# Reordered schedule of the 30-step FFN scan: new chunk groups, placement of the hardware loop, attention-tail plan and residual finals

A Trainium2 kernel in raw Bass, reviewed for correctness before it was run.

## The reference

~~~python
import numpy as np
import jax
import jax.numpy as jnp
def _softmax(x, axis=-1):
    return jax.nn.softmax(x, axis=axis)
def _gelu(x):
    return jax.nn.gelu(x, approximate=True)
def _silu(x):
    return jax.nn.silu(x)
def _sigmoid(x):
    return jax.nn.sigmoid(x)
def _layernorm(x, axis=-1, eps=1e-05):
    m = jnp.mean(x, axis=axis, keepdims=True)
    v = jnp.var(x, axis=axis, keepdims=True)
    return (x - m) / jnp.sqrt(v + eps)
def _scatter_add(tgt, idx, src, axis=0):
    return tgt.at[idx].add(src)
def _segment_sum(src, seg, n):
    return jax.ops.segment_sum(src, seg, n)
kernel_name = 'mk_gnn_ffn_d1_gnn_r8_624727'
def setup_inputs(seed: int=0):
    np.random.seed(seed)
    _w = jnp.asarray
    def _rec_inputs():
        import jax
        import jax.numpy as jnp
        _gk = jax.random.key(seed)
        x = -0.0003713 + 1 * jax.random.normal(jax.random.fold_in(_gk, 1), (6250, 256), jnp.float32)
        _s = jax.random.randint(jax.random.fold_in(_gk, 2), (100000,), 0, 6250, jnp.int32)
        _d = jax.random.randint(jax.random.fold_in(_gk, 3), (100000,), 0, 6250, jnp.int32)
        _loop = jnp.arange(6250, dtype=jnp.int32)
        src = jnp.concatenate([_s, _d, _loop])
        dst = jnp.concatenate([_d, _s, _loop])
        _o = jnp.argsort(dst, stable=True)
        src = src[_o]
        dst = dst[_o]
        return (x, src, dst)
    x, src, dst = _rec_inputs()
    def _L0_gnn_setup():
        import jax, jax.numpy as jnp
        import numpy as np
        N = 6250
        E = 100000
        IN_DIM = 256
        HID = 64
        HEADS = 4
        NEG_SLOPE = 0.2
        def _gat_forward(x, edge_index, W, att_src, att_dst, bias):
            n = x.shape[0]
            h = (x @ W).reshape(n, HEADS, HID)
            a_src = jnp.einsum('nhf,hf->nh', h, att_src)
            a_dst = jnp.einsum('nhf,hf->nh', h, att_dst)
            loop = jnp.arange(n, dtype=edge_index.dtype)
            src = jnp.concatenate([edge_index[0], loop])
            dst = jnp.concatenate([edge_index[1], loop])
            e = jax.nn.leaky_relu(a_src[src] + a_dst[dst], NEG_SLOPE)
            m = jax.ops.segment_max(e, dst, num_segments=n)
            num = jnp.exp(e - m[dst])
            denom = jax.ops.segment_sum(num, dst, num_segments=n)
            alpha = num / denom[dst]
            msg = alpha[:, :, None] * h[src]
            out = jax.ops.segment_sum(msg, dst, num_segments=n)
            out = out.reshape(n, HEADS * HID) + bias
            return jax.nn.relu(out)
        key = jax.random.key(seed)
        k1, k2, k3, k4, k5, k6 = jax.random.split(key, 6)
        x = jax.random.normal(k1, (N, IN_DIM), dtype=jnp.float32)
        edge_index = jax.random.randint(k2, (2, E), 0, N, dtype=jnp.int64)
        W = jax.random.normal(k3, (IN_DIM, HEADS * HID), dtype=jnp.float32) / np.sqrt(IN_DIM)
        att_src = jax.random.normal(k4, (HEADS, HID), dtype=jnp.float32) / np.sqrt(HID)
        att_dst = jax.random.normal(k5, (HEADS, HID), dtype=jnp.float32) / np.sqrt(HID)
        bias = jnp.zeros((HEADS * HID,), dtype=jnp.float32)
        return {'x': x, 'edge_index': edge_index, 'W': W, 'att_src': att_src, 'att_dst': att_dst, 'bias': bias}
    _L0_gnn_all = _L0_gnn_setup()
    _L0_gnn_in = {k: v for k, v in _L0_gnn_all.items() if k in ('W', 'att_src', 'att_dst', 'bias')}
    del _L0_gnn_all
    def _L0_ffn_setup():
        import jax, jax.numpy as jnp
        import numpy as np
        C = 256
        EPS = 1e-05
        N_ITERS = 30
        def _layernorm(x, w, bias):
            mu = jnp.mean(x, axis=-1, keepdims=True)
            var = jnp.mean(jnp.square(x - mu), axis=-1, keepdims=True)
            return (x - mu) * jax.lax.rsqrt(var + EPS) * w + bias
        key = jax.random.key(seed)
        kx, kw, kb, klw, klb = jax.random.split(key, 5)
        x = jax.random.normal(kx, (8, 256, C), dtype=jnp.float32)
        bound = 1.0 / np.sqrt(C)
        W = jax.random.uniform(kw, (C, C), minval=-bound, maxval=bound, dtype=jnp.float32)
        b = jax.random.uniform(kb, (C,), minval=-bound, maxval=bound, dtype=jnp.float32)
        ln_w = jnp.ones((C,), dtype=jnp.float32)
        ln_b = jnp.zeros((C,), dtype=jnp.float32)
        return {'x': x, 'ln_w': ln_w, 'ln_b': ln_b, 'W': W, 'b': b}
    _L0_ffn_all = _L0_ffn_setup()
    _L0_ffn_in = {k: v for k, v in _L0_ffn_all.items() if k in ('ln_w', 'ln_b', 'W', 'b')}
    del _L0_ffn_all
    return {'x': x, 'src': src, 'dst': dst, 'L0_gnn_W': _L0_gnn_in['W'], 'L0_gnn_att_src': _L0_gnn_in['att_src'], 'L0_gnn_att_dst': _L0_gnn_in['att_dst'], 'L0_gnn_bias': _L0_gnn_in['bias'], 'L0_ffn_ln_w': _L0_ffn_in['ln_w'], 'L0_ffn_ln_b': _L0_ffn_in['ln_b'], 'L0_ffn_W': _L0_ffn_in['W'], 'L0_ffn_b': _L0_ffn_in['b']}
def reference(x, src, dst, L0_gnn_W, L0_gnn_att_src, L0_gnn_att_dst, L0_gnn_bias, L0_ffn_ln_w, L0_ffn_ln_b, L0_ffn_W, L0_ffn_b):
    import jax
    import jax.numpy as jnp
    def _L0_gnn_ref(x, edge_index, W, att_src, att_dst, bias):
        import jax, jax.numpy as jnp
        import numpy as np
        N = 6250
        E = 100000
        IN_DIM = 256
        HID = 64
        HEADS = 4
        NEG_SLOPE = 0.2
        def _gat_forward(x, edge_index, W, att_src, att_dst, bias):
            n = x.shape[0]
            h = (x @ W).reshape(n, HEADS, HID)
            a_src = jnp.einsum('nhf,hf->nh', h, att_src)
            a_dst = jnp.einsum('nhf,hf->nh', h, att_dst)
            loop = jnp.arange(n, dtype=edge_index.dtype)
            src = jnp.concatenate([edge_index[0], loop])
            dst = jnp.concatenate([edge_index[1], loop])
            e = jax.nn.leaky_relu(a_src[src] + a_dst[dst], NEG_SLOPE)
            m = jax.ops.segment_max(e, dst, num_segments=n)
            num = jnp.exp(e - m[dst])
            denom = jax.ops.segment_sum(num, dst, num_segments=n)
            alpha = num / denom[dst]
            msg = alpha[:, :, None] * h[src]
            out = jax.ops.segment_sum(msg, dst, num_segments=n)
            out = out.reshape(n, HEADS * HID) + bias
            return jax.nn.relu(out)
        return _gat_forward(x, edge_index, W, att_src, att_dst, bias)
    def _L0_ffn_ref(x, ln_w, ln_b, W, b):
        import jax, jax.numpy as jnp
        import numpy as np
        C = 256
        EPS = 1e-05
        N_ITERS = 30
        def _layernorm(x, w, bias):
            mu = jnp.mean(x, axis=-1, keepdims=True)
            var = jnp.mean(jnp.square(x - mu), axis=-1, keepdims=True)
            return (x - mu) * jax.lax.rsqrt(var + EPS) * w + bias
        def step(h, _):
            h = h + 0.01 * jnp.tanh(h)
            h = h * jax.nn.sigmoid(h)
            h = _layernorm(h, ln_w, ln_b)
            h = jnp.einsum('bsc,dc->bsd', h, W) + b
            return (h, None)
        x, _ = jax.lax.scan(step, x, None, length=N_ITERS)
        return x
    edge_index = jnp.stack([src, dst])
    x = x + _L0_gnn_ref(_layernorm(x, axis=-1), edge_index, L0_gnn_W, L0_gnn_att_src, L0_gnn_att_dst, L0_gnn_bias)
    x = x + _L0_ffn_ref(_layernorm(x, axis=-1)[None], L0_ffn_ln_w, L0_ffn_ln_b, L0_ffn_W, L0_ffn_b)[0]
    return x
_drawn_inputs = setup_inputs
def setup_inputs(seed=0):
    import zlib
    import numpy as np
    out = dict(_drawn_inputs(seed))
    spreads = {'L0_gnn_bias': (0.0, 0.1), 'L0_ffn_ln_w': (1.0, 0.2), 'L0_ffn_ln_b': (0.0, 0.1)}
    factors = {}
    for name, (base, spread) in spreads.items():
        noise = np.random.default_rng([zlib.crc32(name.encode()), seed]).standard_normal(out[name].shape)
        drawn = base * np.exp(spread * noise) if base else spread * noise
        out[name] = jnp.asarray(drawn.astype(out[name].dtype))
    for name, factor in factors.items():
        out[name] = (out[name] * factor).astype(out[name].dtype)
    return out
~~~

## The kernel before

This version passed the check below.

Parts that the change does not touch are left out, as marked.

~~~python
import itertools
import concourse.bass as bass
from concourse import mybir
from contextlib import ExitStack
F32 = mybir.dt.float32
I32 = mybir.dt.int32
I16 = mybir.dt.int16
U32 = mybir.dt.uint32
BF16 = mybir.dt.bfloat16
ALU = mybir.AluOpType
ACT = mybir.ActivationFunctionType
AX = mybir.AxisListType
N, C, H, HID = 6250, 256, 4, 64
E_IN = 206250
P = 128
NT = -(-N // P)
NODES = P * NT
FULL = N // NT
REST = N - FULL * NT
assert FULL == P - 1
HR = HID + 1
SUMS = H * HR
ROW = SUMS + H
T = 13
STEPS = 124
CW = T * STEPS
EPAD = P * CW
E_LAST = E_IN - (P - 1) * CW
assert 0 < E_LAST <= CW
R = 4
TURNS = STEPS // R
assert TURNS * R == STEPS
L = T + 1
FLY = 6
LATE = STEPS - 5
SB = 403
NSB = EPAD // SB
assert NSB * SB == EPAD and NSB == 4 * P and CW == 4 * SB
NS = NT + 1
BATCH = [0, 2, 5, *range(10, NS + 1, 5)]
assert BATCH[-1] == NS
RL = 14
QT = 7
NQ = NT // QT
assert NQ * QT == NT
NEG = -1.0e30
SLOPE = 0.2
EPS = 1e-5
PAD_DST = 8191
ITERS = 30
CH = 2
NC = -(-NT // CH)
SHORT = NT - (NC - 1) * CH
U = 5
assert NC % U == 0 and CH == 2 and SHORT == 1
NA = 2 * U
NB = NC - NA
JOIN = 7
LAG = 9
LOOP = LAG + 1
ALL = ITERS * NC
SECOND = list(range(NA, NC))
ORDER = (list(range(JOIN)) * LAG + list(range(NA)) * (ITERS - LAG) + (SECOND + list(range(JOIN, NA))) * LAG + SECOND)
ALL_U = len(ORDER)
assert ALL_U + (ITERS - LOOP) * NB == ALL and ALL_U % U == NB % U == NA % U == 0
SEEN = {}
FORMER = []
for q, j in enumerate(ORDER):
    FORMER.append(SEEN.get(j))
    SEEN[j] = q
ROUND = JOIN * LAG + NA * (ITERS - LAG)
FT = [0, 4, 8, 14, 21, 28, 35, 42, NT]
NF = len(FT) - 1
FRONT = 3
assert FT[FRONT] == CH * JOIN
OWN_ACT = [2, 2, 3]
assert all(b - a == QT for a, b in zip(FT[FRONT:], FT[FRONT + 1:]))
class Plan:
    def __init__(self, fetch, pace, below, share, norm, scale, own, add, step, mean, root, ready, every):
        n = QT
        self.at = dict(fetch=(fetch, pace, n), below=(below, 1, 1), share=(share, 1, 1), norm=(norm, 1, 1),
                       scale=(scale, step, n), own=(own, step, n), add=(add, step, n), both=(add + 1, step, n),
                       spread=(add + 2, step, n), mean=(mean, 1, 1), root=(root, 1, 1), ready=(ready, every, n))
PLANS = {FRONT: Plan(5, 2, 18, 26, 27, 28, 35, 36, 2, 51, 57, 60, 1)}
for b in range(FRONT + 1, NF):
    q = 19 + 49 * (b - FRONT - 1)
    PLANS[b] = Plan(q, 6, q + 46, q + 54, q + 55, q + 56, q + 63, q + 64, 5, q + 98, q + 106, q + 109, 2)
def due(q, stage):
    for b, plan in PLANS.items():
        first, every, count = plan.at[stage]
        i = q - first
        if 0 <= i < every * count and i % every == 0:
            return b, i // every
    return None
HS = 100.0
class Chain:
    def __init__(self, eng, sem):
        self.eng, self.sem, self.base, self.n, self.reg = eng, sem, 0, 0, 0
    def add(self, ins):
        self.n += 1
        return ins.then_inc(self.sem, 1)
    def mark(self):
        return self.base + self.n
    def wait(self, mark=None):
        self.eng.wait_ge(self.sem, self.reg + (self.mark() if mark is None else mark))
def turns(eng, count, body, chain=None, written=1):
    for i in range(written):
        start = chain.n if chain else 0
        body(i)
    if written == count:
        return
    if chain:
        per = chain.n - start
        chain.base, chain.n = chain.base + chain.n, 0
    with eng.Fori(written, count) as i:
        if chain:
            chain.reg = (i - written) * per
        body(i)
    if chain:
        assert chain.n == per
        chain.base, chain.n, chain.reg = chain.base + per * (count - written), 0, 0
def back(i, u, lag, ring):
    turns_back = (max(lag - u, 0) + ring - 1) // ring
    if isinstance(i, int) and i < turns_back:
        return None
    return i - turns_back, u - lag + turns_back * ring
# ... lines 127 to 140 left out
def part_tiles(b):
    return b * QT, (b + 1) * QT
def wait_count(eng, sem, count):
    if isinstance(count, int) and count <= 0:
        return
    eng.wait_ge(sem, count)
def node_rows(ap, t0, t1):
    pieces = []
# ... lines 149 to 154 left out
def build(nc, x, src, dst, gW, att_src, att_dst, gbias, ln_w, ln_b, fW, fb, out):
    dram = dict(
        srcp=nc.dram_tensor("srcp", (EPAD,), U32).ap(),
        dstp=nc.dram_tensor("dstp", (NSB, SB), I16).ap(),
        haug=nc.dram_tensor("haug", (NODES, ROW), F32).ap(),
        adn=nc.dram_tensor("adn", (NODES, 2 * H), F32).ap(),
        adz=nc.dram_tensor("adz", (EPAD + NODES, H), F32).ap(),
        sums=nc.dram_tensor("sums", (EPAD + 1, ROW), F32).ap(),
    )
    with ExitStack() as ctx:
        sb = lambda name, shape, dt=F32: ctx.enter_context(nc.sbuf_tensor(name, shape, dt))
        sem = lambda name: ctx.enter_context(nc.semaphore(name))
        res = dict(
            ident=sb("ident", [P, P]),
            ones=sb("ones", [P, P]),
            X=sb("X", [P, NT, C]),
# ... lines 171 to 182 left out
            WT=sb("WT", [P, 2, C]),
            b100=sb("b100", [P, C]),
        )
        *attend, s_merged = attention(nc, sem, res, dram, x, src, dst, gW, att_src, att_dst, gbias, ln_w, ln_b, fW, fb)
        iterate = scan_ffn(nc, sem, res, dram, out, s_merged)
        with nc.Block() as block:
            @block.sync
            def _(sp):
                attend[0](sp)
                iterate[0](sp)
            @block.gpsimd
            def _(pool):
                attend[1](pool)
                iterate[1](pool)
            @block.scalar
            def _(act):
                attend[2](act)
                iterate[2](act)
            @block.vector
            def _(dve):
                attend[3](dve)
                iterate[3](dve)
            @block.tensor
            def _(pe):
                attend[4](pe)
                iterate[4](pe)
def attention(nc, sem, res, dram, x, src, dst, gW, att_src, att_dst, gbias, ln_w, ln_b, fW, fb):
    ident, ones, X, mv, rstd, ve = (res[n] for n in ("ident", "ones", "X", "mv", "rstd", "ve"))
# ... lines 211 to 214 left out
    WID = ROW + 2 * H
    ZR = (EPAD + NODES) // P
    assert ZR * P == EPAD + NODES
    with ExitStack() as ctx:
        sb = lambda name, shape, dt=F32: ctx.enter_context(nc.sbuf_tensor(name, shape, dt))
        KEEP = sb("KEEP", [P, CW])
        ZC = sb("ZC", [P, CW])
        AD = sb("AD", [P, H, CW])
        junk = ZC[:, 0:CW // 2].bitcast(BF16)
        G = sb("G", [P, R, T, ROW])
        assert R == 4
        early = G[:, 0:2, :, :].rearrange("p r t f -> p (r t f)")
        HROW = 2 * QT * ROW
        assert HROW + RL * SB // 2 <= 2 * T * ROW
        hrow = early[:, 0:HROW].rearrange("p (a t f) -> p a t f", a=2, t=QT)
        LR = early[:, HROW:HROW + RL * SB // 2].bitcast(I16).rearrange("p (a c) -> p a c", a=RL)
        assert CW * H <= 2 * T * ROW
        raw = G[:, 2:4, :, :].rearrange("p r t f -> p (r t f)")[:, 0:CW * H].rearrange("p (c h) -> p c h", h=H)
        D16 = AD[:, 0, 0:CW // 2].bitcast(I16)
# ... lines 234 to 249 left out
        JB = 3
# ... lines 251 to 259 left out
        RS = sb("RS", [P, 2, H, HR, T])
        flat, flat1 = (RS[:, n, :, :, :].rearrange("p h f t -> p (h f t)") for n in range(2))
        assert CW + JB * 512 // 2 + 4 * P + C <= SUMS * T
        D = flat1[:, 0:CW].bitcast(I32)
        junk1 = flat1[:, CW:CW + JB * 512 // 2].bitcast(BF16).rearrange("p (j c) -> p j c", j=JB)
        xT = flat1[:, CW + JB * 512 // 2:CW + JB * 512 // 2 + 4 * P].rearrange("p (j k n) -> p j k n", j=2, k=2)
        gbb = flat1[:, SUMS * T - C:SUMS * T]
        ends = [0, *itertools.accumulate((2 * C, 2 * WID, 2 * WID, 2 * C, 4 * C))]
        assert ends[-1] <= SUMS * T
        W, W2, W2c, attb, wprod = [flat[:, a:b] for a, b in zip(ends, ends[1:])]
        W, W2, W2c, attb = [m.rearrange("p (k n) -> p k n", k=2) for m in (W, W2, W2c, attb)]
# ... lines 271 to 280 left out
        spare = AD[:, :, :].rearrange("p h c -> p (h c)")
        assert 4 * H * P + 3 * ROW + 6 * H <= H * CW
        tdiag, tm, tw, twT = (spare[:, n * H * P:(n + 1) * H * P].rearrange("p (h q) -> p h q", h=H) for n in range(4))
        last_row, fixed, earlier = (spare[:, 4 * H * P + n * ROW:4 * H * P + (n + 1) * ROW] for n in range(3))
# ... lines 285 to 296 left out
        psum = ctx.enter_context(nc.psum_tensor("psum", [P, 8 * 512], F32))
        bank = [psum[:, i * 512:(i + 1) * 512] for i in range(8)]
        HB = 4
        ps_xt, ps_h, ps_last, ps_b = bank[0:2], bank[2:2 + HB], bank[6], bank[7]
        assert CW <= 4 * 512
        ps_fill = [psum[:, n * 2048:n * 2048 + CW] for n in range(2)]
        assert SUMS * T <= 7 * 512
        ps_m, ps_w = psum[:, 0:SUMS * T].rearrange("p (h f t) -> p h f t", h=H, t=T), bank[7][:, 0:H * L]
        s_in = sem("s_in")
# ... lines 306 to 371 left out
        def by_head(ap):
            return ap.rearrange("p (h l) -> p h l", l=L)
        def gathered(eng, k):
            for q in range(FLY):
                eng.wait_ge(s_g[q], 16 * (((k + 1) * T - q + FLY - 1) // FLY))
        def sync_prepare(sp):
            sp.wait_ge(s_dpad, 1)
# ... lines 379 to 498 left out
        def gpsimd_prepare(pool):
# ... lines 500 to 515 left out
            def find_row(i):
# ... lines 517 to 522 left out
                pool.indirect_dma_start(out=LR[:, i % RL, :], out_offset=None, in_=dstp[:, :],
                                        in_offset=bass.IndirectOffsetOnAxis(ap=cidx[:, i:i + 1], axis=0),
                                        ).then_inc(s_lr[i % RL], 16)
            def root(b):
                t0, t1 = b * QT, (b + 1) * QT
                pool.wait_ge(s_stats, b + 1)
# ... lines 529 to 561 left out
        def vector_prepare(dve):
# ... lines 563 to 614 left out
            def stats(t):
                b = t // QT
                if t % QT == 0:
                    dve.wait_ge(s_x[b], 48 if t < REST else 32)
                ins = v.bn_stats(bst[:, t, :], X[:, t, :])
                if t % QT == QT - 1:
# ... lines 621 to 642 left out
            LAG = 40
# ... lines 644 to 711 left out
        def vector_attend(dve):
# ... lines 713 to 723 left out
            def logit_leaky(k):
                u = k % R
                ch.wait(done["z"])
                ch.add(v.scalar_tensor_tensor(out=by_head(lz[:, u, :])[:, :, 1:L], in0=z[:, k % 2, :, :], scalar=SLOPE,
                                              in1=z[:, k % 2, :, :], op0=ALU.mult, op1=ALU.max))
                done["lz"] = ch.mark()
            def max_forward(k):
                u = k % R
                ch.wait(done["lz"])
                if k == 0:
                    dve.wait_ge(s_reset, 1)
                ch.add(v.tensor_tensor_scan(fw[:, k % 2, :], reset[:, u, 0:H * L], lz[:, u, :], NEG, ALU.add, ALU.max))
                done["fw"] = ch.mark()
            def max_backward(k):
                u = k % R
                ch.wait(done["fw"])
                wait_count(dve, s_rows, k - R + 1)
                ch.add(v.tensor_tensor_scan(bm[:, u, :][:, ::-1], reset[:, u, 1:H * L + 1][:, ::-1], fw[:, k % 2, :][:, ::-1],
                                            NEG, ALU.add, ALU.max))
                done["bm"] = ch.mark()
            def below_max(k):
                u = k % R
                ch.wait(max(done["bm"], done["msg"]))
                v.tensor_tensor(el[:, k % 2, :], lz[:, u, :], bm[:, u, :], ALU.subtract).then_inc(s_el, 1)
                v.tensor_copy(by_head(lz[:, (u + 1) % R, :])[:, :, 0:1], by_head(bm[:, u, :])[:, :, T:L])
            def messages(k):
# ... lines 750 to 755 left out
                ch.add(last)
                done["msg"] = ch.mark()
            def carry_in(k):
                ch.wait(done["msg"])
                dve.wait_ge(s_sums, H * k)
                for h in range(H):
# ... lines 762 to 764 left out
                ch.add(last)
                done["msg"] = ch.mark()
            def sums_of(k, h):
                if h == 0:
                    ch.wait(done["msg"])
                    wait_count(dve, s_rows, k - 1)
                v.tensor_tensor_scan(RS[:, k % 2, h, :, :].rearrange("p f t -> p (f t)"), keep[:, k % 2, :, :].rearrange("p f t -> p (f t)"),
                                     ps_m[:, h, :, :].rearrange("p f t -> p (f t)"), 0.0, ALU.mult, ALU.add).then_inc(s_sums, 1)
            for k in range(STEPS):
                logit_sum(k)
                sums = 0 < k <= LATE
                if sums and k > 1:
                    carry_in(k - 1)
                for h, stage in enumerate((logit_leaky, max_forward, max_backward, below_max)):
                    stage(k)
                    if sums:
# ... lines 781 to 786 left out
        def tensor_prepare(pe):
            mm = nc.tensor.matmul
            pe.wait_ge(s_iota, 1)
            pe.wait_ge(s_lastd, 1)
            mm(ps_last[:, :], ones[:, :], lastd[:, :, :].rearrange("p j q -> p (j q)"), start=True, stop=True).then_inc(s_lastbc, 1)
            pe.wait_ge(s_w2, 1)
            for k in range(2):
                last = mm(ps_b[:, 0:WID], ones[:, :], W2[:, k, :], start=(k == 0), stop=(k == 1))
            last.then_inc(s_colsum, 1)
            def transposes(t):
                if t % QT == 0:
                    pe.wait_ge(s_x[t // QT], 48 if t < REST else 32)
                if t >= 2:
                    pe.wait_ge(s_xtc, t - 1)
# ... lines 801 to 822 left out
            for k in range(2):
                last = mm(ps_b[:, k * P:(k + 1) * P], ones[:, :], bdiag[:, k, :], start=True, stop=True)
            last.then_inc(s_wt, 1)
        ps_trow, ps_twT, ps_tsum = bank[0][:, :], bank[1][:, :], bank[2][:, :]
# ... lines 827 to 841 left out
        def tensor_fix(pe):
            pe.wait_ge(s_tdiag, 1)
            nc.tensor.matmul(ps_trow, ones[:, :], tdiag.rearrange("p h q -> p (h q)"), start=True, stop=True).then_inc(s_trow, 1)
            pe.wait_ge(s_tw, 1)
            for h in range(H):
# ... lines 847 to 849 left out
            for h in range(H):
                last = nc.tensor.matmul(ps_tsum[:, h * HR:(h + 1) * HR], twT[:, h, :], tail[:, h * HR:(h + 1) * HR],
                                        start=True, stop=True)
            last.then_inc(s_tsum, 1)
        def vector_fix(dve):
            ch = Chain(dve, s_dfix)
            v = nc.vector
            heads = lambda ap: ap[:, 0:SUMS].rearrange("p (h f) -> p h f", h=H)
            dve.wait_ge(s_tail, 1)
            for h in range(H):
# ... lines 860 to 880 left out
        def sync(sp):
            sync_prepare(sp)
            with nc.allow_non_contiguous_dma(reason="a step's indices of each partition"):
                for k in range(R):
                    load_idx(sp, k)
# ... lines 886 to 906 left out
def scan_ffn(nc, sem, res, dram, out, s_merged):
# ... lines 908 to 910 left out
    with ExitStack() as ctx:
        sb = lambda name, shape, dt=F32: ctx.enter_context(nc.sbuf_tensor(name, shape, dt))
        Hs = sb("Hs", [P, NT, C])
        own = sb("own", [P, 2, QT, ROW])
        S = sb("S", [P, 2, QT, ROW])
# ... lines 916 to 926 left out
        psum = ctx.enter_context(nc.psum_tensor("ps", [P, 8 * 512], F32))
        assert U == 5 and FT[1] * C == 2 * 512 == (FT[2] - FT[1]) * C and (FT[3] - FT[2]) * C == 3 * 512
        ps_sum = [psum[:, n * 512:m * 512] for n, m in ((4, 6), (6, 8), (0, 3))]
        ps_g = [psum[:, n * 512:(n + 1) * 512] for n in (3, 7, 0, 1, 2)]
        ps_x = [psum[:, n * 512:(n + 1) * 512] for n in (4, 5, 6)]
        XB = [0, 1, 2, 0, 1]
        XD = [2, 2, 5, 3, 3]
# ... lines 934 to 944 left out
        s_x1var = sem("s_x1var")
        s_x1root = sem("s_x1root")
        s_norm = sem("s_norm")
        s_aff = sem("s_aff")
        s_tanh = sem("s_tanh")
        s_add = sem("s_add")
        s_silu = sem("s_silu")
        s_ve = sem("s_ve")
        s_r = sem("s_r")
        s_xp = sem("s_xp")
        s_h2T = sem("s_h2T")
        s_prod = sem("s_prod")
        s_dffn = sem("s_dffn")
        s_bn = sem("s_bn")
        s_pffn = sem("s_pffn")
        s_fin = sem("s_fin")
        s_out = sem("s_out")
        FIRST, MID, LAST = 0, 1, 2
        OUT = [0, JOIN, NA, 15, 20, 23, NC]
        def chunk_rows(ap, j, w):
            return ap[:, j * CH:j * CH + w, :].rearrange("p a c -> p (a c)")
        def width(j):
            return SHORT if j == NC - 1 else CH
        def iterate(eng, step, last=ITERS):
            for q, j in enumerate(ORDER):
                step(q, j, q % U, lambda d: width((ORDER + SECOND)[q + d]))
            with eng.Fori(LOOP, last) as it:
                for n, j in enumerate(SECOND):
                    step(it * NB + (ALL_U - LOOP * NB + n), j, n % U, lambda d: width(SECOND[(n + d) % NB]))
        def sync(sp):
            sp.wait_ge(s_merged, 16)
            for b in range(NF):
                if 2 <= b <= FRONT + 1:
                    sp.wait_ge(s_agg, b - 1)
                if b > FRONT + 1:
                    sp.wait_ge(s_taken, b - FRONT - 1)
                t0, t1 = FT[b:b + 2]
                sp.dma_start(own[:, b % 2, 0:t1 - t0, :], haug.rearrange("(p i) c -> p i c", i=NT)[:, t0:t1, :]).then_inc(s_own[b], 16)
            parts = 0
            for j0, j1 in zip(OUT, OUT[1:]):
                sp.wait_ge(s_fin, j1)
                for p0, p1, t0, t1, rows in node_rows(out, j0 * CH, min(j1 * CH, NT)):
                    sp.dma_start(rows, X[p0:p1, t0:t1, :]).then_inc(s_out, 16)
                    parts += 1
            sp.wait_ge(s_out, 16 * parts)
        def gpsimd(pool):
            pool.wait_ge(s_merged, 16)
            ch = Chain(pool, s_pffn)
            g = nc.gpsimd
            def end_row(b, i):
                t = FT[b] + i
                wait_count(pool, s_S[t % FLY], 16 * (t // FLY))
                if i == 0 and b >= 2:
                    pool.wait_ge(s_scaled, b - 1)
                pool.indirect_dma_start(out=S[:, b % 2, i, :], out_offset=None, in_=sums[:, :],
# ... lines 1000 to 1007 left out
            def add(q, j, u, w):
                pool.wait_ge(s_tanh, q + 1)
                wait_count(pool, s_silu, q + 1 - U)
                pool.nop(nofuse=True)
                g.tensor_tensor(h1[:, u, 0:w * C], chunk_rows(Hs, j, w), th[:, u, 0:w * C], ALU.add).then_inc(s_add, 1)
            def root(q, u, w):
                pool.wait_ge(s_ve, q + 1)
                wait_count(pool, s_aff, q + 1 - U)
                g.tensor_tensor(r100[:, u, 0:w], cve[:, u, 0:w], half_neg[:, 0:w], ALU.pow).then_inc(s_r, 1)
            for b in range(FRONT):
                for i in range(FT[b + 1] - FT[b]):
                    end_row(b, i)
# ... lines 1020 to 1022 left out
                    add(q, q, q, CH)
            for q in range(4):
                root(q, q, CH)
            roots(2)
            add(4, 4, 4, CH)
            def step(q, j, u, near):
                if isinstance(q, int):
                    if q < 5:
                        return
                    if due(q, "fetch"):
                        end_row(*due(q, "fetch"))
                    if due(q, "root"):
                        roots(due(q, "root")[0])
                add(q, j, u, near(0))
                if not (isinstance(q, int) and q < 4 + 3):
                    root(q - 3, (u - 3) % U, near(-3))
            iterate(pool, step)
            for q in range(ALL - 3, ALL):
                root(q, q % U, width(q - (ALL - NC)))
        def scalar(act):
            def shares(b):
                act.wait_ge(s_below, b + 1)
                n = FT[b + 1] - FT[b]
                nc.scalar.activation(share[:, b % 2, :, 0:n, :], below[:, b % 2, :, 0:n, :], ACT.Exp).then_inc(s_share, 1)
            def own_tile(b, i):
                if i == 0:
                    act.wait_ge(s_own[b], 16)
                    act.wait_ge(s_part, b + 1)
                for h in range(H):
                    o = own[:, b % 2, i, h * HR:h * HR + HID]
                    last = nc.scalar.activation(o, o, ACT.Copy, scale=part[:, b % 2, 1, i, h:h + 1])
                return last
            def normalise(b, i):
                t = FT[b] + i
                if i == 0:
                    act.wait_ge(s_x1root, b + 1)
                last = nc.scalar.activation(Hs[:, t, :], X[:, t, :], ACT.Identity,
# ... lines 1060 to 1062 left out
            def front_own(b):
                for i in range(OWN_ACT[b]):
                    last = own_tile(b, i)
                last.then_inc(s_ownw, 1)
            def front_rows(b):
                for i in range(FT[b + 1] - FT[b]):
                    normalise(b, i)
            def silu(q, u, w):
                act.wait_ge(s_add, q + 1)
                wait_count(act, s_xp, q + 1 - U)
                wait_count(act, s_ve, q + 1 - U)
                nc.scalar.activation(h2[:, u, 0:w * C], h1[:, u, 0:w * C], ACT.Silu, scale=1.0 / HS).then_inc(s_silu, 1)
            def copy_t(q, u, w):
                act.wait_ge(s_xp, q + 1)
                wait_count(act, s_prod, q + 1 - U)
                nc.scalar.activation(h2T[:, u, 0:w * C], ps_x[XB[u]][:, 0:w * C], ACT.Copy).then_inc(s_h2T, 1)
            def tanh(q, j, u, w):
                if not isinstance(q, int):
                    act.wait_ge(s_aff, q + (1 - NB))
                elif FORMER[q] is None:
                    act.wait_ge(s_norm, j + 1)
                else:
                    act.wait_ge(s_aff, FORMER[q] + 1)
                wait_count(act, s_add, q + 1 - U)
                act.nop(nofuse=True)
                nc.scalar.activation(th[:, u, 0:w * C], chunk_rows(Hs, j, w), ACT.Tanh, scale=1.0 / HS).then_inc(s_tanh, 1)
            for b in range(2):
                shares(b)
                front_own(b)
            front_rows(0)
            tanh(0, 0, 0, CH)
            tanh(1, 1, 1, CH)
            shares(2)
            silu(0, 0, CH)
            silu(1, 1, CH)
            front_own(2)
            front_rows(1)
            tanh(2, 2, 2, CH)
            tanh(3, 3, 3, CH)
            copy_t(0, 0, CH)
            copy_t(1, 1, CH)
            silu(2, 2, CH)
            silu(3, 3, CH)
            copy_t(2, 2, CH)
            copy_t(3, 3, CH)
            front_rows(2)
            tanh(4, 4, 4, CH)
            def step(q, j, u, near):
                if isinstance(q, int):
                    if q < 5:
                        return
                    if due(q, "share"):
                        shares(due(q, "share")[0])
                    if due(q, "own"):
                        own_tile(*due(q, "own")).then_inc(s_ownt, 1)
                    if due(q, "ready"):
                        normalise(*due(q, "ready"))
                tanh(q, j, u, near(0))
                silu(q - 1, (u - 1) % U, near(-1))
                if not (isinstance(q, int) and q < 4 + 3):
                    copy_t(q - 3, (u - 3) % U, near(-3))
            iterate(act, step)
            silu(ALL - 1, (ALL - 1) % U, SHORT)
            for q in range(ALL - 3, ALL):
                copy_t(q, q % U, width(q - (ALL - NC)))
        def vector(dve):
            dve.wait_ge(s_merged, 16)
            ch = Chain(dve, s_dffn)
            v = nc.vector
            ch.add(v.memset(cve[:, :, :], 0.0))
            def shares(b):
                t0, t1 = FT[b:b + 2]
                i, n = b % 2, t1 - t0
                for q in range(FLY):
                    dve.wait_ge(s_S[q], 16 * ((t1 - q + FLY - 1) // FLY))
                ch.add(v.tensor_tensor(nmax[:, i, 0:n, :], S[:, i, 0:n, SUMS:ROW], eself[:, t0:t1, :], ALU.max))
                ch.wait()
                v.tensor_tensor(below[:, i, 0, 0:n, :], S[:, i, 0:n, SUMS:ROW], nmax[:, i, 0:n, :], ALU.subtract)
                v.tensor_tensor(below[:, i, 1, 0:n, :], eself[:, t0:t1, :], nmax[:, i, 0:n, :], ALU.subtract).then_inc(s_below, 1)
            def norms(b):
                i, n = b % 2, FT[b + 1] - FT[b]
                d = den[:, i, 0:n, :]
                dve.wait_ge(s_share, b + 1)
# ... lines 1146 to 1151 left out
                v.tensor_tensor(part[:, i, :, 0:n, :], share[:, i, :, 0:n, :], d.unsqueeze(1).to_broadcast([P, 2, n, H]),
                                ALU.mult).then_inc(s_part, 1)
            def tile_heads(ap, width):
                return ap[:, :, 0:H * width].rearrange("p t (h f) -> p t h f", h=H)[:, :, :, 0:HID]
            def weighted(to, rows, b, a, i0, i1):
                return v.tensor_tensor(tile_heads(to, HID if a == 0 else HR), tile_heads(rows, HR),
                                       part[:, b % 2, a, i0:i1, :].unsqueeze(3).to_broadcast([P, i1 - i0, H, HID]), ALU.mult)
            def gathered(b, i0, i1):
# ... lines 1160 to 1198 left out
            def later_part(q):
# ... lines 1200 to 1203 left out
                if due(q, "scale"):
# ... lines 1205 to 1208 left out
                    if i == QT - 1:
                        ins.then_inc(s_scaled, 1)
                    else:
                        ch.add(ins)
                        at[b, "scaled"] = ch.mark()
                if due(q, "add"):
                    b, i = due(q, "add")
                    if i < QT - 1:
                        ch.wait(at[b, "scaled"])
                    else:
                        dve.wait_ge(s_scaled, b + 1)
                    dve.wait_ge(s_ownt, (b - FRONT) * QT + i + 1)
                    ins = own_added(b, i, i + 1)
                    if i == QT - 1:
                        ins.then_inc(s_taken, 1)
                    else:
                        ch.add(ins)
                        at[b, "own"] = ch.mark()
                if due(q, "both"):
                    b, i = due(q, "both")
                    if i < QT - 1:
                        ch.wait(at[b, "own"])
                    else:
                        dve.wait_ge(s_taken, b - FRONT + 1)
                    ch.add(added(b, i, i + 1, hs_rows(b, i, i + 1)))
                    at[b, "added"] = ch.mark()
# ... lines 1235 to 1248 left out
            def moments(q, u, w):
                dve.wait_ge(s_bn, 2 * q + 1)
                dve.nop(nofuse=True)
                for a in range(w):
                    last = v.bn_aggr(cmv[:, u, a, :], cst[:, u, a, :])
                last.then_inc(s_bn, 1)
            def variance(q, u, w):
                dve.wait_ge(s_bn, 2 * q + 2)
                wait_count(dve, s_r, q + 1 - U)
                v.tensor_scalar(cve[:, u, 0:w], cmv[:, u, 0:w, 1], EPS, 1.0 / (HS * HS), ALU.add, ALU.mult).then_inc(s_ve, 1)
            def affine(q, j, u, a, w):
                if a == 0:
                    dve.wait_ge(s_prod, q + 1)
                    dve.wait_ge(s_r, q + 1)
                if a >= w:
                    return
                ins = v.scalar_tensor_tensor(out=Hs[:, j * CH + a, :], in0=ps_g[u][:, a * C:(a + 1) * C],
                                             scalar=r100[:, u, a:a + 1], in1=b100[:, :], op0=ALU.mult, op1=ALU.add)
                if a == w - 1:
                    ins.then_inc(s_aff, 1)
            def final(j):
                w = width(j)
                dve.wait_ge(s_aff, (SEEN[j] if j < NA else ALL - NC + j) + 1)
                v.scalar_tensor_tensor(out=chunk_rows(X, j, w), in0=chunk_rows(Hs, j, w), scalar=1.0 / HS,
                                       in1=chunk_rows(X, j, w), op0=ALU.mult, op1=ALU.add).then_inc(s_fin, 1)
            def spread_of(q, u, w):
                stats(q, u, w)
                moments(q, u, w)
                variance(q, u, w)
            for b in range(2):
                shares(b)
                norms(b)
                all_weighted(b)
            all_added(0)
            all_added(1)
            shares(2)
            norms(2)
            all_weighted(2)
            for q in range(4):
                spread_of(q, q, CH)
            all_added(2)
            AHEAD = 3
            done = {ROUND + 4 + j: j for j in range(JOIN)} | {ALL_U - 10 + j - JOIN: j for j in range(JOIN, NA)}
            def step(q, j, u, near, lead=True):
                ahead = (q + AHEAD, (u + AHEAD) % U)
                lead = lead and not (isinstance(q, int) and q + AHEAD < 4)
                if isinstance(q, int):
                    later_part(q)
                if lead:
                    stats(*ahead, near(AHEAD))
                affine(q, j, u, 0, near(0))
                if lead:
                    moments(*ahead, near(AHEAD))
                affine(q, j, u, 1, near(0))
                if lead:
                    variance(*ahead, near(AHEAD))
                if isinstance(q, int) and q in done:
                    final(done[q])
            iterate(dve, step, ITERS - 1)
            ready = NA
            for n, j in enumerate(SECOND):
                step(ALL - NB + n, j, n % U, lambda d: width((SECOND + SECOND)[n + d]), n < NB - AHEAD)
                for _ in range(n // U):
                    if ready < j - 1:
                        final(ready)
                        ready += 1
            for j in range(ready, NC):
                final(j)
        def tensor(pe):
            def heads(ap, width):
                return ap[:, 0:H * width].rearrange("p (h f) -> p h f", h=H)[:, :, 0:HID]
            def add_own(b):
                pe.wait_ge(s_scaled, b + 1)
                pe.wait_ge(s_ownw, b + 1)
                for j in range(FT[b + 1] - FT[b]):
                    to = heads(ps_sum[b][:, j * C:(j + 1) * C], HID)
                    nc.tensor.matmul(to, ident[:, :], heads(Hs[:, FT[b] + j, :], HID), start=True, stop=False)
                    last = nc.tensor.matmul(to, ident[:, :], heads(own[:, b % 2, j, :], HR), start=False, stop=True)
                last.then_inc(s_agg, 1)
            def transposes(q, u, w):
                if isinstance(q, int) and q in (0, 2):
                    pe.wait_ge(s_added, q // 2 + 1)
                pe.wait_ge(s_silu, q + 1)
                wait_count(pe, s_h2T, q + 1 - XD[u])
                for n in range(w * 2):
                    last = nc.tensor.transpose(ps_x[XB[u]][:, n * P:(n + 1) * P], h2[:, u, n * P:(n + 1) * P], ident[:, :])
                last.then_inc(s_xp, 1)
            def product(q, u, w):
                if isinstance(q, int) and q in (1, 2):
                    pe.wait_ge(s_added, q + 1)
                pe.wait_ge(s_h2T, q + 1)
                wait_count(pe, s_aff, q + 1 - U)
                for a in range(w):
                    for k in range(2):
# ... lines 1343 to 1345 left out
            add_own(0)
            add_own(1)
            transposes(0, 0, CH)
            transposes(1, 1, CH)
            add_own(2)
            product(0, 0, CH)
            product(1, 1, CH)
            transposes(2, 2, CH)
            transposes(3, 3, CH)
            product(2, 2, CH)
            product(3, 3, CH)
            def step(q, j, u, near):
                if not (isinstance(q, int) and q < 4):
                    transposes(q, u, near(0))
                if not (isinstance(q, int) and q < 4 + 2):
                    product(q - 2, (u - 2) % U, near(-2))
            iterate(pe, step)
            for q in range(ALL - 2, ALL):
                product(q, q % U, width(q - (ALL - NC)))
        return sync, gpsimd, scalar, vector, tensor
def kernel(x, src, dst, L0_gnn_W, L0_gnn_att_src, L0_gnn_att_dst, L0_gnn_bias,
           L0_ffn_ln_w, L0_ffn_ln_b, L0_ffn_W, L0_ffn_b):
    import numpy as np
    import concourse.bacc as bacc
    from concourse.bass_utils import run_bass_kernel_spmd
    arrays = {
        "x": x, "src": src, "dst": dst, "gnn_W": L0_gnn_W, "att_src": L0_gnn_att_src,
        "att_dst": L0_gnn_att_dst, "gnn_bias": L0_gnn_bias, "ln_w": L0_ffn_ln_w, "ln_b": L0_ffn_ln_b,
        "ffn_W": L0_ffn_W, "ffn_b": L0_ffn_b,
    }
    arrays = {n: np.ascontiguousarray(a) for n, a in arrays.items()}
    arrays["src"] = arrays["src"].view(np.uint32)
    nc = bacc.Bacc("TRN2", target_bir_lowering=False, num_devices=1)
    args = [nc.dram_tensor(n, a.shape, mybir.dt.from_np(a.dtype), kind="ExternalInput").ap() for n, a in arrays.items()]
    out = nc.dram_tensor("out", (N, C), F32, kind="ExternalOutput").ap()
    build(nc, *args, out)
    return run_bass_kernel_spmd(nc, [arrays], core_ids=[0]).results[0]["out"]
~~~

## The change

The scan over 25 two-tile chunks now runs in five stretches, so that no short stretch has to carry a whole group alone. Chunks 10 to 16 start early beside 7 to 9, all of 10 to 24 then run together, and 17 to 24 finish alone. The regular rounds of the common stretch go into a hardware loop that starts at `TOGETHER` and runs `LOOPS` times alike on every engine that calls `iterate`, with unrolled code before and after. The attention tail is spread over more slots, and the residual finals are placed a few slots after each chunk's last step, so that output DMAs can begin earlier.

~~~diff
--- before.py
+++ after.py
@@ -52,24 +52,24 @@
 NC = -(-NT // CH)
 SHORT = NT - (NC - 1) * CH
 U = 5
 assert NC % U == 0 and CH == 2 and SHORT == 1
-NA = 2 * U
-NB = NC - NA
-JOIN = 7
-LAG = 9
-LOOP = LAG + 1
+LAG = 12
+JOIN, NA, NB = 7, 10, 17
+LATER = list(range(NA, NC))
+ORDER = (list(range(JOIN)) * LAG + list(range(NA)) * (ITERS - LAG) + (list(range(NA, NB)) + list(range(JOIN, NA))) * LAG
+         + LATER * (ITERS - LAG) + list(range(NB, NC)) * LAG)
 ALL = ITERS * NC
-SECOND = list(range(NA, NC))
-ORDER = (list(range(JOIN)) * LAG + list(range(NA)) * (ITERS - LAG) + (SECOND + list(range(JOIN, NA))) * LAG + SECOND)
-ALL_U = len(ORDER)
-assert ALL_U + (ITERS - LOOP) * NB == ALL and ALL_U % U == NB % U == NA % U == 0
+assert len(ORDER) == ALL and len(LATER) % U == 0
+TOGETHER = ORDER.index(NC - 1) + 1
+LOOPS = ITERS - LAG - 1
+APART = TOGETHER + LOOPS * len(LATER)
+assert all(ORDER[q] == LATER[(q - TOGETHER) % len(LATER)] for q in range(TOGETHER - len(LATER), APART))
 SEEN = {}
 FORMER = []
 for q, j in enumerate(ORDER):
     FORMER.append(SEEN.get(j))
     SEEN[j] = q
-ROUND = JOIN * LAG + NA * (ITERS - LAG)
 FT = [0, 4, 8, 14, 21, 28, 35, 42, NT]
 NF = len(FT) - 1
 FRONT = 3
 assert FT[FRONT] == CH * JOIN
@@ -80,12 +80,12 @@
         n = QT
         self.at = dict(fetch=(fetch, pace, n), below=(below, 1, 1), share=(share, 1, 1), norm=(norm, 1, 1),
                        scale=(scale, step, n), own=(own, step, n), add=(add, step, n), both=(add + 1, step, n),
                        spread=(add + 2, step, n), mean=(mean, 1, 1), root=(root, 1, 1), ready=(ready, every, n))
-PLANS = {FRONT: Plan(5, 2, 18, 26, 27, 28, 35, 36, 2, 51, 57, 60, 1)}
+PLANS = {FRONT: Plan(5, 3, 25, 33, 34, 35, 42, 43, 4, 70, 77, 80, 2)}
 for b in range(FRONT + 1, NF):
-    q = 19 + 49 * (b - FRONT - 1)
-    PLANS[b] = Plan(q, 6, q + 46, q + 54, q + 55, q + 56, q + 63, q + 64, 5, q + 98, q + 106, q + 109, 2)
+    q = 24 + 67 * (b - FRONT - 1)
+    PLANS[b] = Plan(q, 8, q + 54, q + 62, q + 63, q + 64, q + 71, q + 72, 9, q + 130, q + 138, q + 141, 3)
 def due(q, stage):
     for b, plan in PLANS.items():
         first, every, count = plan.at[stage]
         i = q - first
@@ -959,19 +959,23 @@
         s_pffn = sem("s_pffn")
         s_fin = sem("s_fin")
         s_out = sem("s_out")
         FIRST, MID, LAST = 0, 1, 2
-        OUT = [0, JOIN, NA, 15, 20, 23, NC]
+        OUT = [0, JOIN, NA, NB, 20, 23, NC]
         def chunk_rows(ap, j, w):
             return ap[:, j * CH:j * CH + w, :].rearrange("p a c -> p (a c)")
         def width(j):
             return SHORT if j == NC - 1 else CH
-        def iterate(eng, step, last=ITERS):
-            for q, j in enumerate(ORDER):
-                step(q, j, q % U, lambda d: width((ORDER + SECOND)[q + d]))
-            with eng.Fori(LOOP, last) as it:
-                for n, j in enumerate(SECOND):
-                    step(it * NB + (ALL_U - LOOP * NB + n), j, n % U, lambda d: width(SECOND[(n + d) % NB]))
+        def iterate(eng, step):
+            def one(q):
+                step(q, ORDER[q], q % U, lambda d: width(ORDER[q + d]))
+            for q in range(TOGETHER):
+                one(q)
+            with eng.Fori(0, LOOPS) as r:
+                for n, j in enumerate(LATER):
+                    step(r * len(LATER) + (TOGETHER + n), j, (TOGETHER + n) % U, lambda d: width(LATER[(n + d) % len(LATER)]))
+            for q in range(APART, ALL):
+                one(q)
         def sync(sp):
             sp.wait_ge(s_merged, 16)
             for b in range(NF):
                 if 2 <= b <= FRONT + 1:
@@ -1037,9 +1041,9 @@
                 if not (isinstance(q, int) and q < 4 + 3):
                     root(q - 3, (u - 3) % U, near(-3))
             iterate(pool, step)
             for q in range(ALL - 3, ALL):
-                root(q, q % U, width(q - (ALL - NC)))
+                root(q, q % U, width(ORDER[q]))
         def scalar(act):
             def shares(b):
                 act.wait_ge(s_below, b + 1)
                 n = FT[b + 1] - FT[b]
@@ -1077,9 +1081,9 @@
                 wait_count(act, s_prod, q + 1 - U)
                 nc.scalar.activation(h2T[:, u, 0:w * C], ps_x[XB[u]][:, 0:w * C], ACT.Copy).then_inc(s_h2T, 1)
             def tanh(q, j, u, w):
                 if not isinstance(q, int):
-                    act.wait_ge(s_aff, q + (1 - NB))
+                    act.wait_ge(s_aff, q + (1 - len(LATER)))
                 elif FORMER[q] is None:
                     act.wait_ge(s_norm, j + 1)
                 else:
                     act.wait_ge(s_aff, FORMER[q] + 1)
@@ -1123,9 +1127,9 @@
                     copy_t(q - 3, (u - 3) % U, near(-3))
             iterate(act, step)
             silu(ALL - 1, (ALL - 1) % U, SHORT)
             for q in range(ALL - 3, ALL):
-                copy_t(q, q % U, width(q - (ALL - NC)))
+                copy_t(q, q % U, width(ORDER[q]))
         def vector(dve):
             dve.wait_ge(s_merged, 16)
             ch = Chain(dve, s_dffn)
             v = nc.vector
@@ -1267,9 +1271,9 @@
                 if a == w - 1:
                     ins.then_inc(s_aff, 1)
             def final(j):
                 w = width(j)
-                dve.wait_ge(s_aff, (SEEN[j] if j < NA else ALL - NC + j) + 1)
+                dve.wait_ge(s_aff, SEEN[j] + 1)
                 v.scalar_tensor_tensor(out=chunk_rows(X, j, w), in0=chunk_rows(Hs, j, w), scalar=1.0 / HS,
                                        in1=chunk_rows(X, j, w), op0=ALU.mult, op1=ALU.add).then_inc(s_fin, 1)
             def spread_of(q, u, w):
                 stats(q, u, w)
@@ -1287,12 +1291,13 @@
             for q in range(4):
                 spread_of(q, q, CH)
             all_added(2)
             AHEAD = 3
-            done = {ROUND + 4 + j: j for j in range(JOIN)} | {ALL_U - 10 + j - JOIN: j for j in range(JOIN, NA)}
-            def step(q, j, u, near, lead=True):
+            done = {SEEN[j] + 5 + 2 * (j - j0): j for j0, j1 in ((0, JOIN), (JOIN, NA), (NA, NB)) for j in range(j0, j1)}
+            done.update({SEEN[j] + 2: j for j in range(NB, NC)})
+            def step(q, j, u, near):
                 ahead = (q + AHEAD, (u + AHEAD) % U)
-                lead = lead and not (isinstance(q, int) and q + AHEAD < 4)
+                lead = not isinstance(q, int) or 4 <= q + AHEAD < ALL
                 if isinstance(q, int):
                     later_part(q)
                 if lead:
                     stats(*ahead, near(AHEAD))
@@ -1303,18 +1308,11 @@
                 if lead:
                     variance(*ahead, near(AHEAD))
                 if isinstance(q, int) and q in done:
                     final(done[q])
-            iterate(dve, step, ITERS - 1)
-            ready = NA
-            for n, j in enumerate(SECOND):
-                step(ALL - NB + n, j, n % U, lambda d: width((SECOND + SECOND)[n + d]), n < NB - AHEAD)
-                for _ in range(n // U):
-                    if ready < j - 1:
-                        final(ready)
-                        ready += 1
-            for j in range(ready, NC):
-                final(j)
+            iterate(dve, step)
+            for q in range(ALL, ALL + 2):
+                final(done[q])
         def tensor(pe):
             def heads(ap, width):
                 return ap[:, 0:H * width].rearrange("p (h f) -> p h f", h=H)[:, :, 0:HID]
             def add_own(b):
@@ -1360,9 +1358,9 @@
                 if not (isinstance(q, int) and q < 4 + 2):
                     product(q - 2, (u - 2) % U, near(-2))
             iterate(pe, step)
             for q in range(ALL - 2, ALL):
-                product(q, q % U, width(q - (ALL - NC)))
+                product(q, q % U, width(ORDER[q]))
         return sync, gpsimd, scalar, vector, tensor
 def kernel(x, src, dst, L0_gnn_W, L0_gnn_att_src, L0_gnn_att_dst, L0_gnn_bias,
            L0_ffn_ln_w, L0_ffn_ln_b, L0_ffn_W, L0_ffn_b):
     import numpy as np
~~~

## The check

The check is the build for the chip, then a run in the instruction-level simulator with its race detector on. The run must end, and the outputs must be finite and agree with the reference within bounds. The ways it can end:

A. it passes
B. a data race: two accesses to the same memory (SBUF, PSUM or DRAM) that nothing orders, a PSUM bank conflict among them
C. a semaphore race: a wait that different increments can meet, or an increment or clear that is not ordered with a wait and can change what the wait sees
D. deadlock or hang: instructions wait on each other for ever, whether the build finds the cycle, the simulator stops, or the run times out
E. NaN or inf turns up in an output or on the way
F. wrong values: finite, but they differ from the reference by more than the check allows
G. a read of memory that was never written or still holds another tile's data, or an access out of bounds
H. the build refuses the kernel: no space, an operand or instruction that the hardware rules do not allow, or a check of the builder such as low-precision accumulation
I. the chip stops the program with an error

## The review, before the run

**Order and counts.** The pieces of `ORDER` are 84 + 180 + 120 + 270 + 96 = 750 = `ALL`, and every chunk appears 30 times. The `LATER` stretch starts at 384, so `TOGETHER` = 399, `LOOPS` = 17 and `APART` = 654. The asserts hold.

**Slot rotation.** `(TOGETHER + n) % U` agrees with `q % U`, and a trip of 15 keeps it. `XB`/`XD`, `ps_g[u]` and the waits with `q + 1 - U` therefore see the same sequence as before.

**Former-step waits.** Inside the loop the previous visit of a chunk is always q-15, and `q + (1 - len(LATER))` asks for exactly that. The smallest distance elsewhere is 7 in the first stretch and 8 in the last. The old order already ran at 7.

**Widths.** `near(-3)` on the first trip gives chunks 22, 23, 24, which is right. `near(3)` on the last trip names 10 to 12 where 17 to 19 follow, but all are two tiles wide. The epilogues use `width(ORDER[q])`, and the last `silu` with `SHORT` matches chunk 24. `lead` stops at `q + AHEAD < ALL`, so no index runs off the end.

**Attention-tail plan.** No stage of two parts overlaps, so `due` drops nothing.
- Part 3 is ready at 80..92, and chunk 7 starts at 91 with tiles 14 and 15 ready at 80 and 82.
- Part 5 is ready by 250, before slot 264.
- Part 7 has scale 289..343, spread ending at 353, mean 355, root 363 and ready 366..384. Chunk 24 starts at 398.
- All of these lie below 399, in unrolled code.
- Reuse of `S` is guarded by `s_scaled`: the fetch of part 6 starts at 158 and the scale of part 4 ends at 142. Reuse of `own` by parts 5 to 7 is guarded by `s_taken`.
- For parts from 4 on, add i now comes before scale i+1 (offset 8, step 9). The mark `at[b, "scaled"]` still belongs to scale i.

**Finals: the place that deserves the least trust.** A final is issued only by `if isinstance(q, int) and q in done: final(done[q])`, plus the two calls for slots 750 and 751. The keys are:
- chunks 0..6: `SEEN` is 254 + j, keys 259..277, unrolled;
- chunks 7..9: `SEEN` 381..383, keys 386, 389, 392, unrolled;
- chunks 10..16: `SEEN` 639..645, keys 644, 647, 650, 653, 656, 659, 662;
- chunks 17..24: keys 744..751, unrolled or explicit.

The loop covers slots 399..653, including the last `LATER` round. There q is `r * len(LATER) + (TOGETHER + n)`, a register expression and not an int. Keys 644, 647, 650 and 653 can never match, so chunks 10, 11, 12 and 13 get no final. No later code picks them up; the old tail walked `ready` over every remaining chunk.

**Consequence for `s_fin`.** It receives 21 increments instead of 25. The sync engine waits with `sp.wait_ge(s_fin, j1)` for 7, 10, 17, 20, 23 and 25. The wait for 17 is met late, after chunk 20's final, and sends rows of chunks 10..13 without the FFN term. The wait for 20 is met after chunk 23. The wait for 23 can never be met, because the vector engine ends at 21. The sync engine waits for ever and the run does not end.

**Does something fail earlier?** The mistimed output DMA of chunks 10..16 reads `X` tiles that nobody writes any more, and their earlier writes are ordered before it, so it is no race. Only the vector engine increments `s_fin`, in program order. The short output rows are wrong values, but the run never reaches the comparison. `done[750]` and `done[751]` exist, so the build raises no KeyError.

**Numerics and shapes.** Formulas, dtypes and buffers are unchanged.

Chances: A 3%, B 3%, C 1%, D 90%, E 0.5%, F 1.5%, G 0.5%, H 0.5%, I 0%.

Forecast: D.

## The result

The version deadlocked.

~~~text
DeadlockException: Deadlock detected!
simulate(): machine quiescent with 5 timeline(s) still parked — deadlock:
  core 0 I-1234: parked on SemWait { wait: SyncWait { sync_type: semaphore, id: 241, ant_name: Some("s_fin"), wait_mode: sem_ge_imm, wait_value: Some(23), wait_reg: None }, receive_overhead_ns: 0 }
  core 0 I-40026: parked on SemWait { wait: SyncWait { sync_type: semaphore, id: 97, ant_name: Some("barrier_Pool_Activation_PE_DVE_SP_release"), wait_mode: sem_ge_imm, wait_value: Some(1), wait_reg: None }, receive_overhead_ns: 4 }
  core 0 I-40028: parked on SemWait { wait: SyncWait { sync_type: semaphore, id: 97, ant_name: Some("barrier_Pool_Activation_PE_DVE_SP_release"), wait_mode: sem_ge_imm, wait_value: Some(1), wait_reg: None }, receive_overhead_ns: 12 }
  core 0 I-40030: parked on SemWait { wait: SyncWait { sync_type: semaphore, id: 97, ant_name: Some("barrier_Pool_Activation_PE_DVE_SP_release"), wait_mode: sem_ge_imm, wait_value: Some(1), wait_reg: None }, receive_overhead_ns: 11 }
  core 0 I-40034: parked on SemWait { wait: SyncWait { sync_type: semaphore, id: 96, ant_name: Some("barrier_Pool_Activation_PE_DVE_SP_gather"), wait_mode: sem_ge_imm, wait_value: Some(4), wait_reg: None }, receive_overhead_ns: 8 }
  The program has branches, so an instruction said to be still to come may never run.
  Core 0: SP is stuck at I-1234 (DMACopy, kernel.py:991): s_fin (Sem241) is 21 and must be >= 23. Everything found on this core that adds to it has run; DVE I-33499 (TensorScalarPtr, kernel.py:1276) is the last in program order.
  Core 0: ACT is stuck at I-40026 (EventSemaphore, just after kernel.py:1082): barrier_Pool_Activation_PE_DVE_SP_release (Sem97) is 0 and must be >= 1. PL I-40035 (EventSemaphore) would add 4, but comes 1 instruction after I-40034, where PL is stuck.
  Core 0: PE is stuck at I-40028 (EventSemaphore, just after kernel.py:1341): barrier_Pool_Activation_PE_DVE_SP_release (Sem97) is 0 and must be >= 1. PL I-40035 (EventSemaphore) would add 4, but comes 1 instruction after I-40034, where PL is stuck.
  Core 0: PL is stuck at I-40034 (EventSemaphore, just after kernel.py:1020): barrier_Pool_Activation_PE_DVE_SP_gather (Sem96) is 3 and must be >= 4. SP I-40031 (Drain, just after kernel.py:991) would add 1, but comes 5 instructions after I-1234, where SP is stuck.
  Core 0: DVE is stuck at I-40030 (EventSemaphore, just after kernel.py:1276): barrier_Pool_Activation_PE_DVE_SP_release (Sem97) is 0 and must be >= 1. PL I-40035 (EventSemaphore) would add 4, but comes 1 instruction after I-40034, where PL is stuck.
~~~

## The repair

A later version passed the same check. Against the failing version:

~~~diff
--- before.py
+++ after.py
@@ -1286,19 +1286,20 @@
             all_added(0)
             all_added(1)
             shares(2)
             norms(2)
             all_weighted(2)
             for q in range(4):
                 spread_of(q, q, CH)
             all_added(2)
             AHEAD = 3
-            done = {SEEN[j] + 5 + 2 * (j - j0): j for j0, j1 in ((0, JOIN), (JOIN, NA), (NA, NB)) for j in range(j0, j1)}
+            done = {q0 + 3 * (j - j0): j for j0, j1, q0 in ((0, JOIN, SEEN[0] + 5), (JOIN, NA, SEEN[JOIN] + 5), (NA, NB, APART + 2))
+                    for j in range(j0, j1)}
             done.update({SEEN[j] + 2: j for j in range(NB, NC)})
             def step(q, j, u, near):
                 ahead = (q + AHEAD, (u + AHEAD) % U)
                 lead = not isinstance(q, int) or 4 <= q + AHEAD < ALL
                 if isinstance(q, int):
                     later_part(q)
                 if lead:
                     stats(*ahead, near(AHEAD))
                 affine(q, j, u, 0, near(0))
~~~

## Why

**What fails.** The vector engine issues the residual finals of the scan from its slot function:

`if isinstance(q, int) and q in done:`
`final(done[q])`

Two more calls follow after `iterate`, for slots 750 and 751. Each `final` adds 1 to `s_fin`, and the kernel has 25 chunks.

**Slots in the hardware loop.** `LATER` holds chunks 10 to 24, and its stretch of `ORDER` starts at slot 84 + 180 + 120 = 384. This gives `TOGETHER` = 399, `LOOPS` = 17 and `APART` = 399 + 17 × 15 = 654. Slots 399 to 653 are therefore emitted by `with eng.Fori(0, LOOPS) as r:`, where q is `r * len(LATER) + (TOGETHER + n)`. That is a loop expression, so the `isinstance` test is false and no key in that range can match.

**Keys of the failing version.** The formula for chunks 0 to 16 is `SEEN[j] + 5 + 2 * (j - j0)`.
- Chunks 0 to 6 have `SEEN` 254 to 260 and keys 259 to 277. All are unrolled.
- Chunks 7 to 9 have `SEEN` 381 to 383 and keys 386, 389 and 392. All are unrolled.
- Chunks 10 to 16 have `SEEN` 639 to 645 and keys 644, 647, 650, 653, 656, 659 and 662. The first four lie in the loop.
- Chunks 17 to 24 have keys 744 to 751. All are reached.

Chunks 10 to 13 thus get no final, and 25 − 4 = 21. The tool reports the same number: "s_fin (Sem241) is 21 and must be >= 23. Everything found on this core that adds to it has run".

**The waiter.** In its code order the sync engine first loads `own`, then runs the output loop with `sp.wait_ge(s_fin, j1)` for 7, 10, 17, 20, 23 and 25. The fifth wait asks for 23. In the vector engine's code order every `final` it owns has already run, the last at `kernel.py:1276`. No engine holds anything back, so this is not a cycle: the increments were never emitted. The other four parked engines are a consequence. Pool needs a fourth arrival at the closing barrier, and that arrival is the sync engine's Drain, which stands behind the stuck output DMA.

Before the change this could not arise. `iterate(dve, step, ITERS - 1)` left the last round outside the loop, and the `ready` sweep issued the finals of chunks 10 to 24 explicitly.

**The repair.** The part that cures it is `(NA, NB, APART + 2)`. The keys of chunks 10 to 16 become 656, 659, 662, 665, 668, 671 and 674, all in the unrolled tail 654 to 749. All 25 finals are emitted, in chunk order, so each `s_fin` count again stands for the chunks that the output DMA sends. `final` still waits for `SEEN[j] + 1`, which is at most 646 for chunks 10 to 16, so starting later is harmless. The missing work is restored; the wait is not merely lowered.

The new form `q0 + 3 * (j - j0)` changes nothing for the first two groups: `SEEN` is consecutive there, so the keys remain 259 to 277 and 386, 389, 392.

**Not settled.** The message gives the count but does not name the chunks; that they are 10 to 13 follows from the arithmetic above. The failing run did not reach a comparison of outputs. By the code, the wait for 17 is met only after chunk 20's final, and the rows of chunks 10 to 13 are sent without the FFN term.

## On a chip

It would hang on a chip too: the code emits only 21 increments of `s_fin`, so a wait for 23 can never be met there either. The Trainium skill's page Debugging Trainium Hangs lists unsatisfiable semaphore waits among the causes of kernel hangs, which end in an execution timeout; this kernel was not run on a chip.

## The review in hindsight

The review was right in letter, cause and numbers. What decided it was to write out every key of `done` and lay it against slots 399 to 653, where "q is `r * len(LATER) + (TOGETHER + n)`, a register expression and not an int". From there it counted 21 increments against the waits 7, 10, 17, 20, 23 and 25 and named the wait for 23, which is the one the tool reports.

It also asked whether something would fail before the hang. It ruled out a race on `X` and a missing key for slots 750 and 751, and noted that the run would not reach the comparison that could show the wrong rows of chunks 10 to 13. The run bears out the order: the deadlock was the first failure. The sums for the new `ORDER`, the widths and the attention-tail plan hold up when counted again, and the repair touches none of those lines.

## What to carry to other kernels

When a change moves the bounds of a hardware loop, list every action that is selected at build time by slot number and check that none of its slots falls inside the loop. Where the index there is a register expression, as it is here, a test such as `isinstance(q, int)` drops the action without an error. Then count the increments that will be executed, those in a loop once per trip, against the highest wait. An assertion that every key of `done` lies outside `TOGETHER` to `APART - 1` would state the rule in the build (not run).
